# Re-timing of the projection, statistics, K-rotation and V-take steps, with layer statistics placed between the two row-max units

A Trainium2 kernel in raw Bass, reviewed for correctness before it was run.

## The reference

~~~python
import numpy as np
import jax
import jax.numpy as jnp
def _softmax(x, axis=-1):
    return jax.nn.softmax(x, axis=axis)
def _gelu(x):
    return jax.nn.gelu(x, approximate=True)
def _silu(x):
    return jax.nn.silu(x)
def _sigmoid(x):
    return jax.nn.sigmoid(x)
def _layernorm(x, axis=-1, eps=1e-05):
    m = jnp.mean(x, axis=axis, keepdims=True)
    v = jnp.var(x, axis=axis, keepdims=True)
    return (x - m) / jnp.sqrt(v + eps)
def _scatter_add(tgt, idx, src, axis=0):
    return tgt.at[idx].add(src)
def _segment_sum(src, seg, n):
    return jax.ops.segment_sum(src, seg, n)
kernel_name = 'mk_sandwich_d1_jaxref_r4_343e3b'
def setup_inputs(seed: int=0):
    np.random.seed(seed)
    _w = jnp.asarray
    def _L0_attn_setup():
        import jax, jax.numpy as jnp
        import numpy as np
        H = 16
        G = 4
        THETA = 10000.0
        def _rope(x, cos, sin):
            x0 = x[..., ::2]
            x1 = x[..., 1::2]
            r0 = x0 * cos - x1 * sin
            r1 = x0 * sin + x1 * cos
            return jnp.stack([r0, r1], axis=-1).reshape(x.shape)
        key = jax.random.key(seed)
        ks = jax.random.split(key, 5)
        B, S, D = (2, 512, 256)
        return {'x': jax.random.normal(ks[0], (B, S, D), jnp.float32), 'Wq': jax.random.normal(ks[1], (D, D), jnp.float32) * 0.02, 'Wk': jax.random.normal(ks[2], (D, D // G), jnp.float32) * 0.02, 'Wv': jax.random.normal(ks[3], (D, D // G), jnp.float32) * 0.02, 'Wo': jax.random.normal(ks[4], (D, D), jnp.float32) * 0.02}
    _L0_attn_in = _L0_attn_setup()
    def _L0_ffn_setup():
        import jax, jax.numpy as jnp
        import numpy as np
        THRESH_FACTOR = 0.7
        def ternary_quantize(w):
            delta = THRESH_FACTOR * jnp.mean(jnp.abs(w))
            return jnp.where(w > delta, 1.0, jnp.where(w < -delta, -1.0, 0.0)).astype(w.dtype)
        key = jax.random.key(seed)
        k1, k2, k3 = jax.random.split(key, 3)
        B, S, D_IN, D_OUT = (8, 1024, 256, 256)
        inp = {'input': jax.random.normal(k1, (B, S, D_IN), dtype=jnp.float32), 'weight': jax.random.normal(k2, (D_OUT, D_IN), dtype=jnp.float32) * (1.0 / np.sqrt(D_IN)), 'alpha': jnp.ones((1,), dtype=jnp.float32), 'bias': jax.random.normal(k3, (D_OUT,), dtype=jnp.float32) * (1.0 / np.sqrt(D_IN))}
        return inp
    _L0_ffn_in = _L0_ffn_setup()
    _d = {'L0_attn_x': _L0_attn_in['x'], 'L0_attn_Wq': _L0_attn_in['Wq'], 'L0_attn_Wk': _L0_attn_in['Wk'], 'L0_attn_Wv': _L0_attn_in['Wv'], 'L0_attn_Wo': _L0_attn_in['Wo'], 'L0_ffn_weight': _L0_ffn_in['weight'], 'L0_ffn_alpha': _L0_ffn_in['alpha'], 'L0_ffn_bias': _L0_ffn_in['bias']}
    _x0 = _d['L0_attn_x']
    _d['L0_attn_x'] = jax.random.normal(jax.random.fold_in(jax.random.key(seed), 1), (8, 1024, 256), dtype=_x0.dtype)
    del _x0
    return _d
def reference(L0_attn_x, L0_attn_Wq, L0_attn_Wk, L0_attn_Wv, L0_attn_Wo, L0_ffn_weight, L0_ffn_alpha, L0_ffn_bias):
    def _L0_attn_ref(x, Wq, Wk, Wv, Wo):
        import jax, jax.numpy as jnp
        import numpy as np
        H = 16
        G = 4
        THETA = 10000.0
        def _rope(x, cos, sin):
            x0 = x[..., ::2]
            x1 = x[..., 1::2]
            r0 = x0 * cos - x1 * sin
            r1 = x0 * sin + x1 * cos
            return jnp.stack([r0, r1], axis=-1).reshape(x.shape)
        B, S, D = x.shape
        hd = D // H
        Hkv = H // G
        q = x @ Wq
        k = x @ Wk
        v = x @ Wv
        k = jnp.repeat(k.reshape(B, S, Hkv, hd), G, axis=2)
        v = jnp.repeat(v.reshape(B, S, Hkv, hd), G, axis=2)
        inv = 1.0 / THETA ** (jnp.arange(0, D, 2, dtype=jnp.float32) / D)
        ang = jnp.arange(S, dtype=jnp.float32)[:, None] * inv[None, :]
        q = _rope(q, jnp.cos(ang)[None], jnp.sin(ang)[None])
        angk = ang[:, :hd // 2]
        k = _rope(k, jnp.cos(angk)[None, :, None, :], jnp.sin(angk)[None, :, None, :])
        q = q.reshape(B, S, H, hd).transpose(0, 2, 1, 3)
        k = k.transpose(0, 2, 1, 3)
        v = v.transpose(0, 2, 1, 3)
        scores = jnp.einsum('bhqd,bhkd->bhqk', q, k) / jnp.sqrt(jnp.float32(D))
        p = jax.nn.softmax(scores, axis=-1)
        o = jnp.einsum('bhqk,bhkd->bhqd', p, v)
        o = o.transpose(0, 2, 1, 3).reshape(B, S, D)
        return o @ Wo
    def _L0_ffn_ref(input, weight, alpha, bias):
        import jax, jax.numpy as jnp
        import numpy as np
        THRESH_FACTOR = 0.7
        def ternary_quantize(w):
            delta = THRESH_FACTOR * jnp.mean(jnp.abs(w))
            return jnp.where(w > delta, 1.0, jnp.where(w < -delta, -1.0, 0.0)).astype(w.dtype)
        w_ternary = ternary_quantize(weight)
        w_eff = w_ternary * alpha
        out = jnp.einsum('bsd,od->bso', input, w_eff) + bias
        return out
    x = L0_attn_x
    x = x + _layernorm(_L0_attn_ref(_layernorm(x, axis=-1), L0_attn_Wq, L0_attn_Wk, L0_attn_Wv, L0_attn_Wo), axis=-1)
    x = x + _layernorm(_L0_ffn_ref(_layernorm(x, axis=-1), L0_ffn_weight, L0_ffn_alpha, L0_ffn_bias), axis=-1)
    return x
_drawn_inputs = setup_inputs
def setup_inputs(seed=0):
    import zlib
    import numpy as np
    out = dict(_drawn_inputs(seed))
    spreads = {}
    factors = {'L0_attn_Wq': 3.738, 'L0_attn_Wk': 3.697, 'L0_ffn_bias': 8.0}
    for name, (base, spread) in spreads.items():
        noise = np.random.default_rng([zlib.crc32(name.encode()), seed]).standard_normal(out[name].shape)
        drawn = base * np.exp(spread * noise) if base else spread * noise
        out[name] = jnp.asarray(drawn.astype(out[name].dtype))
    for name, factor in factors.items():
        out[name] = (out[name] * factor).astype(out[name].dtype)
    return out
~~~

## The kernel before

This version passed the check below.

Parts that the change does not touch are left out, as marked.

~~~python
import concourse.bass as bass
from concourse import mybir
from contextlib import ExitStack
F32 = mybir.dt.float32
F16 = mybir.dt.float16
I32 = mybir.dt.int32
ALU = mybir.AluOpType
ACT = mybir.ActivationFunctionType
AX = mybir.AxisListType
P = 128
B, S, D = 8, 1024, 256
H, HKV = 16, 4
G = H // HKV
HD = D // H
NPAIR = HD // 2
HALF = S // 2
KT = S // P
ST = HALF // P
DT = D // P
EPS = 1e-5
THETA = 10000.0
SCALE = float(D) ** -0.5
THRESH = 0.7
QPARTS = (0, 0, 1)
KPARTS = (0, 1, 0)
NBLK = len(QPARTS)
PRODUCTS = ((0, 0), (0, 1), (1, 0))
KROWS = NBLK * HD
MROWS = 2
ROW_UNIT = 32768.0
EXPONENT = 0x7F800000
SROWS = KROWS + MROWS
SIDE = P // 2
NPH = H // 2
KVP = G // 2
JORDER = (0, 2, 1, 3)
RING = 3
PSLOTS = 4
LAG = 2
STEPS = HKV * KT
LEAD = 12
TURN = (-LEAD) % KT + 1
LAST = B - 1
NGROUP = 2 * HKV
FOLD = 2 * G * HALF // P
VCOLS = 2 * HD
PRO_ALONE = {11: [("XT", 0, 0), ("XT", 1, 0)], 12: [("XT", 0, 1), ("XT", 1, 1)], 14: [("K", 0)], 15: [("K", 1)],
             17: [("Q", 0, 0, 0)], 18: [("Q", 0, 0, 1)], 19: [("Q", 0, 1, 0)], 20: [("Q", 0, 1, 1)]}
PRO_EARLY = {11: [("XT", 0, 0), ("XT", 1, 0)], 12: [("XT", 0, 1), ("XT", 1, 1)], 17: [("K",)],
             19: [("Q", 0, 0)], 21: [("Q", 0, 1)]}
PRO = {0: [("XT", 0, 0)], 1: [("XT", 1, 0)], 2: [("XT", 0, 1)], 3: [("XT", 1, 1)],
       6: [("K",)], 16: [("Q", 0, 0)], 30: [("Q", 0, 1)]}
PRO1 = {0: [("V", 0)], 1: [("V", 1)], 2: [("V", 2)], 3: [("V", 3)],
        16: [("Q", 1, 0)], 30: [("Q", 1, 1)]}
PRO1_ALONE = {21: [("V", 0), ("V", 1)], 22: [("V", 2), ("V", 3)], 23: [("WT",)],
              25: [("Q", 1, 0, 0)], 26: [("Q", 1, 0, 1)], 27: [("Q", 1, 1, 0)], 28: [("Q", 1, 1, 1)]}
EPI = {8: [("WO", 0, 1)], 9: [("WO", 1, 1)], 10: [("WO", 2, 1)], 11: [("WO", 3, 1)],
       20: [("HT", 0)], 22: [("HT", 1)], 25: [("FF", 0, 2)], 27: [("FF", 2, 2)]}
EPI_ALONE = {8: [("WO", 0, 1)], 9: [("WO", 1, 1)], 10: [("WO", 2, 1)], 11: [("WO", 3, 1)],
             20: [("HT", 0), ("HT", 1)],
             25: [("FF", 0, 1)], 26: [("FF", 1, 1)], 27: [("FF", 2, 1)], 28: [("FF", 3, 1)]}
X_MOM_FIRST, X_MOM = (0, 1, 2, 5, 6, 7, 8, 8), (0, 0, 1, 1, 2, 2, 3, 3)
A_MOM, Y_MOM, F_MOM = (9, 10, 11, 12), (16, 16, 16, 16), (27, 27, 30, 30)
INVERT, SCALED = {22: 0, 4: -1}, {27: 0, 7: -1}
X_NORM_FIRST, X_NORM, A_NORM, Y_NORM, F_NORM = 9, 18, 13, 17, 31
ACT_SPLIT, BIAS = {21: 0, 23: 1}, {26: (0, 1), 28: (2, 3)}
X_LOAD_FIRST, X_LOAD, STORE, RES_LOAD = 13, 5, 3, 6
K_ROT, Q_ROT_FIRST, Q_ROT = 18, 22, 8
K_SWAP = 18
K_STAGE = 23
Q_STAGE, Q_LOAD, Q_LOAD_FIRST = 14, 16, 6
XT_JOBS = ((0, 0), (1, 0), (0, 1), (1, 1))
X_SPLIT_FIRST, X_SPLIT = {13: (0, 1, 2, 3)}, {1: (0,), 2: (1,), 3: (2,), 4: (3,)}
ALL = (0, 2)
Q_HALF = ("Q0", "Q1")
ROT_OPS = (3, 6, 6)
ROT_ALL = sum(ROT_OPS)
SPLIT_OPS = (2, 2, 2)
SPLIT_ALL = sum(SPLIT_OPS)
def rot_at(row, what):
    return row * ROT_ALL + {"K": 0, "Q0": 3, "Q1": 9}[what]
def split_at(row, what):
    return row * SPLIT_ALL + {"K": 0, "Q0": 2, "Q1": 4}[what]
JOIN_OPS = 8
SPLIT_ACT = DT
ACT_UNIT = 1024.0
X_UNIT = 1024.0
W_UNIT = 64.0
class Half:
    def __init__(self, b, qc, scores=True, maxima=STEPS, turned=range(1, HKV + 1), pro=None, pro1=None,
                 epi=None, late=None, rot=None, base=0, first=0, steps=STEPS, load_x=None, mom=None, flush=True,
                 after=()):
# ... lines 93 to 124 left out
                for job in self.jobs_behind(s, i):
                    self.place[job] = n
                    n += 1
        self.count = n
    def turns(self, s):
        return s % KT == TURN and s // KT + 1 in self.turned
    def jobs(self, s):
        out = [("MT", s // KT)] if self.turns(s) else []
        if self.pro is not None:
            out += (PRO_ALONE if self.alone else PRO_EARLY if self.early else PRO).get(s, [])
        if self.pro1 is not None:
            out += (PRO1 if self.scores else PRO1_ALONE if self.alone else {}).get(s, [])
        if self.epi is not None:
            out += (EPI_ALONE if self.alone else EPI).get(s, [])
        return out
    def values_at(self, s):
        return {3: ALL} if self.jobs_behind(s, 1) else {1: (0, 1), 3: (1, 2)}
    def jobs_behind(self, s, i):
        if i == 1 and self.scores:
            return [job for job in self.jobs(s) if job[0] != "MT"]
        if i == 3:
            return [job for job in self.jobs(s) if job[0] == "MT" or not self.scores]
        return []
    def ring_free(self, n):
        if n >= RING:
            return self.base + n - RING + 1
        return self.base - min(((count - n - 1) % RING for count in self.after), default=0)
    def done(self, *job):
        return self.base + self.place[job] + 1
def sandwich_kernel(nc, x, wq, wk, wv, wo, wf, alpha, bias, rope_q, rope_k, out):
    ctx = ExitStack()
    with ctx:
        def sb(name, shape, dt):
            return ctx.enter_context(nc.sbuf_tensor(name, shape, dt))
        def sem(name):
            return ctx.enter_context(nc.semaphore(name))
        q_rows = sb("q_rows", [P, 2, NPH, HALF], F16)
        k_rows = sb("k_rows", [P, HKV, S], F16)
        q_dram = nc.dram_tensor("q_stage_dram", (2, NBLK, HD, 2, NPH, HALF), F16, kind="Internal").ap()
        k_dram = nc.dram_tensor("k_stage_dram", (NBLK, HD, HKV, S), F16, kind="Internal").ap()
# ... lines 165 to 185 left out
        inv_dram = nc.dram_tensor("inv_sums_dram", (DT, 2 * G, HALF), F32, kind="Internal").ap()
# ... lines 187 to 222 left out
        ring = ctx.enter_context(nc.psum_tensor("ring", [P, RING, 512], F32))
        smax = ctx.enter_context(nc.psum_tensor("smax", [P, 2, 2, 512], F32))
        pv = ctx.enter_context(nc.psum_tensor("pv", [P, 512], F32))
# ... lines 226 to 353 left out
        def rotate_first_q(eng, h, r, op, done):
# ... lines 355 to 357 left out
            eng.wait_ge(ring_read, h.done("Q", 0, 1, 1))
            eng.tensor_tensor(rot_mul[:, 2 * r, :], even, cs[:, r, :], ALU.mult).then_inc(done, 1)
            eng.tensor_tensor(rot_mul[:, 2 * r + 1, :], odd, cs[:, 1 - r, :], ALU.mult).then_inc(done, 1)
            eng.wait_ge(done, 2)
            eng.tensor_tensor(rot_out[:, r, :], rot_mul[:, 2 * r, :], rot_mul[:, 2 * r + 1, :], op).then_inc(done, 1)
        def rotate_k(eng, h):
            own, other = rot_in[:, 0, 0, :], rot_in[:, 0, 1, :]
            eng.wait_ge(k_swapped, (h.pro + 1) * 4 * 16)
# ... lines 366 to 372 left out
        def rotate_q(eng, h, row, a):
            cs = cs_q[:, :, a * HALF:(a + 1) * HALF]
            even, odd = rot_in[:, 1, 0, :], rot_in[:, 1, 1, :]
            before = rot_at(row, Q_HALF[a])
            eng.wait_ge(ring_read, h.base)
            at_least(eng, rot_step, before)
            eng.tensor_tensor(rot_mul[:, 0, :], even, cs[:, 0, :], ALU.mult).then_inc(rot_step, 1)
# ... lines 380 to 386 left out
            eng.tensor_tensor(rot_out[:, 1, :], rot_mul[:, 2, :], rot_mul[:, 3, :],
                              ALU.add).then_inc(rot_step, 1)
        def split_k(eng, row, src):
            hi, lo = k_parts[:, 0, :], k_parts[:, 1, :]
            before = split_at(row, "K")
# ... lines 392 to 404 left out
        def split_x(eng, h, n):
# ... lines 406 to 408 left out
            before = (h.pro - 1) * len(XT_JOBS) + n
            eng.wait_ge(ring_read, h.done("XT", dt, c))
            eng.wait_ge(ring_full, h.base)
            eng.tensor_copy(hi, src).then_inc(x_high, 1)
# ... lines 413 to 424 left out
        def norm_attention(eng, nth):
            normalise(eng, act, act, st_a, ST, a_norm, nth, ST + 1)
            eng.wait_ge(res_loaded, (nth + 1) * 16)
            for t in range(ST):
                eng.wait_ge(a_norm, RAISED + nth * (ST + 1) + 2 + t)
                eng.tensor_tensor(res[:, t, :], res[:, t, :], act[:, t, :], ALU.add).then_inc(y_added, 1)
        def split_act(eng, h, nth, dt):
            eng.wait_ge(ring_read, h.done("HT", dt))
            eng.tensor_copy(act_parts[:, 0, dt, :], actT[:, dt, :]).then_inc(act_part, 1)
            eng.wait_ge(act_part, nth * DT + dt + 1)
            eng.tensor_tensor(act_parts[:, 1, dt, :], actT[:, dt, :], act_parts[:, 0, dt, :], ALU.subtract)\
               .then_inc(act_split, 1)
        def add_bias(eng, h, tiles):
            for t in tiles:
                eng.wait_ge(ring_read, h.done("FF", t, 1) if h.alone else h.done("FF", t // 2 * 2, 2))
                eng.tensor_tensor(act[:, t, :], act[:, t, :], bias_sb[:, :], ALU.add).then_inc(biased, 1)
        def norm_forward(eng, h, nth):
            normalise(eng, act, act, st_f, ST, f_norm, nth, ST + 2)
            if h.alone:
                for t in range(ST):
                    eng.wait_ge(f_norm, RAISED + nth * (ST + 2) + 2 + t)
                    eng.tensor_tensor(res[:, t, :], res[:, t, :], act[:, t, :], ALU.add).then_inc(last_added, 1)
                return
            eng.wait_ge(f_norm, RAISED + nth * (ST + 2) + ST + 1)
            eng.tensor_tensor(res[:, :, :], res[:, :, :], act[:, :, :], ALU.add).then_inc(f_norm, 1)
        def scale_heads(eng, h, pair):
            eng.wait_ge(inv_spread, (h.pair0 + pair + 1) * 16)
            if pair < 0:
                eng.wait_ge(ring_full, h.base)
            elif h.epi is not None:
                eng.wait_ge(ring_full, h.done("WO", ST - 1, 1))
            eng.tensor_tensor(attnT[:, pair % DT, :], pairs[:, pair % DT, :], inv_rows[:, pair % DT, :], ALU.mult)\
               .then_inc(divided, 1)
        def roots(eng, h, s):
# ... lines 459 to 461 left out
            if h.epi is not None:
                nth = h.epi[0] * 2 + h.epi[1]
                for at, st, mom, norm in ((A_NORM, st_a, a_mom, a_norm), (Y_NORM, st_y, y_mom, y_norm),
                                          (F_NORM, st_f, f_mom, f_norm)):
                    if s == at:
                        if h.alone:
                            eng.wait_ge(mom, (nth + 2) * ST + 2)
                        else:
                            join(eng, st, ST, mom, nth)
                        root(eng, st, ST, norm)
        def between(eng, h, s):
            if s in SCALED and (h.scores if SCALED[s] >= 0 else h.flush):
                scale_heads(eng, h, SCALED[s])
            if h.mom is not None and s == h.x_norm:
                normalise(eng, x_in, x_in, st_x, KT, x_norm, h.mom, KT + 1)
            if h.pro is not None:
                if s == K_ROT:
                    rotate_k(eng, h)
                    split_k(eng, h.pro, rot_out[:, 0, :])
                if s in h.x_split:
                    for n in h.x_split[s]:
                        split_x(eng, h, n)
            if h.rot is not None and s == Q_ROT:
                rotate_q(eng, h, *h.rot)
                split_q(eng, *h.rot)
            if h.pro1 is not None and s == 1 - LEAD:
                rotate_q(eng, h, h.pro1, 1)
                split_q(eng, h.pro1, 1)
                split_weights(eng)
            if h.epi is not None:
                nth = h.epi[0] * 2 + h.epi[1]
                if s == A_NORM:
                    norm_attention(eng, nth)
                if s == Y_NORM:
                    normalise(eng, act, res, st_y, ST, y_norm, nth, ST + 1)
                if s in ACT_SPLIT:
                    split_act(eng, h, nth, ACT_SPLIT[s])
                if s in BIAS:
                    add_bias(eng, h, BIAS[s])
                if s == F_NORM:
                    norm_forward(eng, h, nth)
        block = ctx.enter_context(nc.Block())
        @block.sync
        def _(eng):
            eng.sem_inc(stored, RAISED)
            eng.dma_start(x_in[:, :, :], x[0, :, :].rearrange("(t p) d -> p t d", p=P)).then_inc(x_loaded, 16)
            for dst, src in ((wk_in, wk), (wq_in, wq)):
                eng.dma_start(dst[:, :, :], src.rearrange("(t p) n -> p t n", p=P)).then_inc(w_loaded, 16)
            eng.dma_start(cs_k[:, :, :], rope_k).then_inc(proj_loaded, 16)
            eng.dma_start(wv_sb[:, :, :], wv.rearrange("(t p) n -> p t n", p=P)).then_inc(proj_loaded, 16)
            eng.dma_start(cs_q[:, :, :], rope_q.rearrange("c p s -> p c s")).then_inc(proj_loaded, 16)
            for dst, src in ((wf_in, wf), (wo_sb, wo)):
                eng.dma_start(dst[:, :, :], src.rearrange("(t p) n -> p t n", p=P)).then_inc(late_loaded, 16)
            eng.dma_start(bias_sb[:, :], bias.partition_broadcast(P)).then_inc(late_loaded, 16)
            eng.dma_start(alpha_sb[:, :], alpha.partition_broadcast(P)).then_inc(late_loaded, 16)
            def stage_q(b, qc):
                before = split_at(b, Q_HALF[qc])
                at_least(eng, q_loaded[qc], b * 16 * 2)
                for blk, part in enumerate(QPARTS):
                    eng.wait_ge(parts_step, before + 1 + part)
                    eng.dma_start(q_dram[qc, blk, :, :, :, :].rearrange("(e i) r h n -> (i r h) e n", e=2),
                                  q_parts[:, part, :, qc, :]).then_inc(q_staged[qc], 16)
            def load_first_q():
                eng.wait_ge(q_staged[0], 16 * NBLK)
                for heads_of, done in ((slice(0, KVP), q_first), (slice(KVP, NPH), q_loaded[0])):
                    for side in range(2):
                        eng.dma_start(q_rows[side * SIDE:side * SIDE + KROWS, 0, heads_of, :],
                                      q_dram[0, :, :, side, heads_of, :].rearrange("m d h n -> (m d) h n"))\
                           .then_inc(done, 16)
            def load_q(b, qc):
                eng.wait_ge(q_staged[qc], (b + 1) * 16 * NBLK)
                for side in range(2):
                    eng.dma_start(q_rows[side * SIDE:side * SIDE + KROWS, qc, :, :],
                                  q_dram[qc, :, :, side, :, :].rearrange("m d h n -> (m d) h n"))\
                       .then_inc(q_loaded[qc], 16)
            def stage_k(b):
                for g in range(HKV):
# ... lines 539 to 544 left out
            def swap_k(h):
                eng.wait_ge(ring_read, h.done("K", 1) if h.alone else h.done("K"))
                for tile in range(4):
                    own, other = tile * NPAIR * HKV, (tile ^ 1) * NPAIR * HKV
# ... lines 549 to 555 left out
            def load_x(b):
                eng.dma_start(x_in[:, :, :], x[bass.ds(b, 1), :, :]
                              .rearrange("a (t p) d -> p (a t) d", p=P)).then_inc(x_loaded, 16)
            def load_res(b, qc):
                eng.wait_ge(stored, RAISED + (b * 2 + qc) * 16)
                eng.dma_start(res[:, :, :], x[bass.ds(b, 1), qc * HALF:(qc + 1) * HALF, :]
                              .rearrange("a (t p) d -> p (a t) d", p=P)).then_inc(res_loaded, 16)
            def move_heads(h, g):
                eng.wait_ge(heads_read, h.group0 + g + 1)
                at_least(eng, heads_moved, (h.group0 + g) * 32)
                if g % 2 == 0:
# ... lines 567 to 581 left out
            def half(h):
# ... lines 583 to 589 left out
                for s in h.steps:
                    if s % KT == LAG and ((s > LAG and h.scores) or (s == LAG and h.flush)):
                        move_heads(h, s // KT - 1)
                    if h.late is not None and s == STORE:
                        lb, lq = h.late
                        eng.wait_ge(f_norm, RAISED + (lb * 2 + lq + 1) * (ST + 2))
                        eng.dma_start(out[lb, lq * HALF:(lq + 1) * HALF, :].rearrange("(t p) d -> p t d", p=P),
                                      res[:, :, :]).then_inc(stored, 16)
                    if h.epi is not None and s == RES_LOAD:
                        load_res(*h.epi)
                    if h.load_x is not None and h.pro is not None and s == h.x_load:
                        eng.wait_ge(ring_full, h.done("XT", 1, 1))
                        load_x(h.load_x)
                    if s in INVERT and (h.scores if INVERT[s] >= 0 else h.flush):
# ... lines 604 to 610 left out
                    if h.turns(s):
                        nxt = h.qc * HKV + s // KT + 1
                        qc, g = nxt // HKV % 2, nxt % HKV
                        eng.wait_ge(ring_read, h.done("MT", s // KT))
                        for side in range(2):
                            eng.dma_start(q_rows[side * SIDE + KROWS:side * SIDE + SROWS, qc, g * KVP:(g + 1) * KVP, :],
                                          max_rows[side * MROWS * KVP * ST:(side + 1) * MROWS * KVP * ST, nxt % 2, :])\
                               .then_inc(max_loaded, 16)
                    if h.scores and h.qc == 1 and s % KT == 0 and s > 0 and h.b is not LAST:
                        eng.wait_ge(ring_full, h.done("ST", s - 1, G - 1))
                        take_k(h.b + 1, s // KT - 1)
                    if h.pro is not None and s == K_SWAP:
# ... lines 623 to 625 left out
                    if h.epi is not None and s == STEPS - 1 and h.alone:
                        eb, eq = h.epi
                        for t in range(ST):
                            at = eq * HALF + t * P
                            eng.wait_ge(last_added, t + 1)
                            eng.dma_start(out[eb, at:at + P, :], res[:, t, :]).then_inc(stored, 16)
                if h.alone and h.pro is not None:
                    eng.wait_ge(consts, CONSTS)
# ... lines 634 to 639 left out
            schedule(half, eng)
            eng.wait_ge(stored, RAISED + (2 * B - 1 + ST) * 16)
        @block.gpsimd
        def _(eng):
# ... lines 644 to 650 left out
                                  pattern=[[-1, P]], channel_multiplier=1).then_inc(consts, 1)
            eng.memset(ones[:, :], 1.0).then_inc(consts, 1)
            eng.memset(m_half[:, :], -0.5).then_inc(consts, 1)
            eng.memset(zeros[:, :, :], 0.0).then_inc(consts, 1)
            eng.memset(k_rows[:, :, :], -ROW_UNIT).then_inc(consts, 1)
            eng.memset(v_cols[:, :, :, :], 1.0).then_inc(consts, 1)
            eng.wait_ge(consts, CONSTS)
            def take_v(h, b, g):
                eng.tensor_copy(v_cols[:, g, :, :].rearrange("p k (c v) -> p k c v", v=2)[:, :, :, 0], v_next[:, :, g * HD:(g + 1) * HD])\
                   .then_inc(v_ready, 1)
            def half(h):
                for s in h.steps:
                    if h.scores and h.flush and h.qc == 0 and s == 3:
                        eng.wait_ge(pv_step, h.group0 * KT)
                        take_v(h, h.b, HKV - 1)
                    if h.scores and h.qc == 1 and s % KT == 3 and s > KT and h.b is not LAST:
                        g = s // KT - 1
                        eng.wait_ge(pv_step, (h.group0 + g + 1) * KT)
                        take_v(h, h.b + 1, g)
                    if h.alone and h.pro is not None and s == Q_ROT_FIRST:
                        rotate_first_q(eng, h, 1, ALU.add, rot_other)
                        eng.wait_ge(ring_read, h.done("V", 3))
                        for g in range(HKV):
                            take_v(h, 0, g)
                    roots(eng, h, s)
                    if h.alone and h.pro is not None and s == h.x_norm:
                        eng.wait_ge(normed, 4)
                        eng.tensor_tensor(units[:, :], norms[:, :], m_half[:, 0:2], ALU.pow).then_inc(rooted, 1)
                    if not h.alone:
                        between(eng, h, s)
            def prepare(at):
                eng.wait_ge(late_loaded, 4 * 16)
            schedule(half, eng, prepare)
        @block.scalar
        def _(eng):
# ... lines 686 to 698 left out
            def move(dst, src, unit=1.0):
                eng.activation(dst, src, ACT.Copy, scale=unit).then_inc(ring_read, 1)
            def columns(part):
                return (part[0] * HALF // 2, (part[0] + 1) * HALF // 2) if part else (0, HALF)
            def half(h):
                n = 0
                for s in h.steps:
# ... lines 706 to 711 left out
                    for i, j in enumerate(JORDER):
                        if h.scores:
                            eng.wait_ge(ring_full, h.done("ST", s, j))
                            eng.activation(probs[:, s % PSLOTS, j, :], ring[:, n % RING, :], ACT.Exp,
                                           scale=score_unit).then_inc(ring_read, 1)
                            n += 1
                        n = copy_jobs(h, h.jobs_behind(s, i), n)
            def copy_jobs(h, jobs, n):
                for job in jobs:
                    kind, a = job[0], job[1:]
                    src = ring[:, n % RING, :]
                    eng.wait_ge(ring_full, h.done(*job))
                    if kind == "MT":
                        par = (a[0] + 1) % 2
# ... lines 726 to 746 left out
                    elif kind == "HT":
                        eng.activation(actT[:, a[0], :], src, ACT.Copy, scale=ACT_UNIT).then_inc(ring_read, 1)
                    elif kind == "WO":
                        eng.wait_ge(f_norm, RAISED + (h.epi[0] * 2 + h.epi[1]) * (ST + 2))
                        move(act[:, a[0], :], src[:, 0:D])
                    elif kind == "FF":
                        eng.activation(act[:, a[0]:a[0] + a[1], :].rearrange("p t n -> p (t n)"), src[:, 0:a[1] * D],
                                       ACT.Copy, scale=alpha_unit[:, 0:1])\
                           .then_inc(ring_read, 1)
                    n += 1
                return n
            def read_heads(h, g):
                nth = h.group0 + g
                eng.wait_ge(pv_step, (nth + 1) * KT)
                at_least(eng, heads_moved, (nth - 1) * 32)
                eng.activation(heads[:, g % 2, :], pv[:, :], ACT.Copy).then_inc(heads_read, 1)
            schedule(half, eng, prepare)
        @block.tensor
        def _(eng):
# ... lines 766 to 777 left out
            def prepare(at):
                eng.wait_ge(ring_read, at)
            def maxima(h, g, part, side, c):
                nth = h.group0 + g
                at = h.qc * HKV + g
                qc, kv, row = at // HKV % 2, at % HKV, h.b + at // NGROUP
                if part == 0 and side == 1 and c == 0:
                    if h.scores or kv > 0:
                        eng.wait_ge(q_loaded[qc], (row + 1) * 16 * 2)
                    else:
                        eng.wait_ge(q_first, 16 * 2)
# ... lines 789 to 842 left out
            def projections(h, jobs, n):
                for job in jobs:
# ... lines 845 to 889 left out
                    elif kind == "Q":
                        eng.wait_ge(w_parted, 2)
                        eng.wait_ge(x_parted, (h.pro1 if a[0] else h.pro) * len(XT_JOBS))
                        at = a[0] * HALF
                        for k, (xm, wm) in enumerate(PRODUCTS):
# ... lines 895 to 912 left out
                    elif kind == "HT":
                        eng.wait_ge(y_norm, RAISED + (h.epi[0] * 2 + h.epi[1] + 1) * (ST + 1))
                        for t in range(ST):
                            mm = eng.transpose(dst[:, t * P:(t + 1) * P],
                                               act[:, t, a[0] * P:(a[0] + 1) * P], ident[:, :])
                    elif kind == "WO":
                        eng.wait_ge(divided, (h.epi[0] * 2 + h.epi[1] + 1) * 2)
                        for dt in range(DT):
                            mm = eng.matmul(dst[:, 0:D], attnT[:, dt, a[0] * P:(a[0] + 1) * P],
                                            wo_sb[:, dt, :], start=(dt == 0), stop=(dt == DT - 1))
                    elif kind == "FF":
                        eng.wait_ge(act_split, (h.epi[0] * 2 + h.epi[1] + 1) * SPLIT_ACT)
                        for t in range(a[1]):
                            for k in range(2 * DT):
# ... lines 927 to 935 left out
        def _(eng):
# ... lines 937 to 951 left out
            def measure_weights():
                eng.wait_ge(summed, 1)
                eng.tensor_reduce(norms[:, 0:1], smax[:, 1, 0, 0:D], AX.X, ALU.max).then_inc(normed, 1)
                eng.tensor_reduce(norms[:, 1:2], smax[:, 1, 1, 0:HKV * HD], AX.X, ALU.max).then_inc(normed, 1)
                eng.wait_ge(normed, 2)
                eng.tensor_scalar(norms[:, :], norms[:, :], NORM_LEAST, None, ALU.max).then_inc(normed, 2)
            def scale_weights():
                eng.wait_ge(rooted, 1)
# ... lines 960 to 977 left out
                eng.tensor_scalar(alpha_unit[:, :], alpha_sb[:, :], 1.0 / ACT_UNIT, None, ALU.mult)\
                   .then_inc(alpha_scaled, 1)
                eng.wait_ge(w_prep, 1)
                eng.tensor_scalar(delta[:, 0:1], smax[:, 0, 1, 0:1], 1.0 / (D * D), THRESH, ALU.mult, ALU.mult)\
                   .then_inc(w_prep, 1)
                eng.wait_ge(w_prep, 2)
                eng.tensor_scalar(delta[:, 1:2], delta[:, 0:1], -1.0, None, ALU.mult).then_inc(w_prep, 1)
                eng.wait_ge(w_prep, 3)
                eng.tensor_scalar(wf_tern[:, :, :], wf_in[:, :, :], delta[:, 0:1], None, ALU.is_gt)\
                   .then_inc(w_prep, 1)
                eng.tensor_scalar(wf_neg[:, :, :], wf_in[:, :, :], delta[:, 1:2], None, ALU.is_lt)\
                   .then_inc(w_prep, 1)
                eng.wait_ge(w_prep, 5)
                eng.tensor_tensor(wf_tern[:, :, :], wf_tern[:, :, :], wf_neg[:, :, :], ALU.subtract)\
                   .then_inc(w_prep, 1)
            def moments(src, st, mom, t, tiles):
                for i in range(t, t + tiles):
                    eng.bn_stats(st[0][:, i, :], src[:, i, :]).then_inc(mom, 1)
            def join_here(st, n, mom, nth):
                bn, mv, nm, ve = st[:4]
                at = (nth + 1) * n
                eng.wait_ge(mom, at)
                for i in range(n):
                    eng.bn_aggr(mv[:, i, :], bn[:, i, :]).then_inc(mom, 1)
                eng.wait_ge(mom, at + n)
                eng.tensor_scalar(nm[:, :], mv[:, :, 0], -1.0, None, ALU.mult).then_inc(mom, 1)
                eng.tensor_scalar(ve[:, :], mv[:, :, 1], EPS, None, ALU.add).then_inc(mom, 1)
            def due(s, when):
                return (when.index(s), when.count(s)) if s in when else None
            def reduce_max(h, g, unit):
                eng.wait_ge(max_full, (h.group0 + g) * G * ST + unit + 1)
                side, at = 1 - unit % 2, (1 - unit % 2) * KVP * ST + unit // 2
                eng.tensor_reduce(row_max[:, g % 2, at:at + 1],
                                  smax[:, side, :, :].rearrange("p c n -> p (c n)"),
                                  AX.X, ALU.max).then_inc(max_read, 1)
            def invert(h, pair):
                eng.wait_ge(heads_moved, (h.pair0 + pair + 1) * 2 * 32)
                eng.reciprocal(inv_sums[:, pair % DT, :], sums[:, pair % DT, :]).then_inc(inverted, 1)
            def split_max(h, g):
                nth, par = h.group0 + g, g % 2
                eng.wait_ge(max_read, (nth + 1) * G * ST)
                if h.scores:
                    eng.wait_ge(ring_full, h.done("MT", g - 3) if g >= 3 else h.base)
                m1, m2 = max_parts[:, par, :, 0, :], max_parts[:, par, :, 1, :]
                rows = row_max[:, par, :].rearrange("p (r n) -> p r n", r=2)
                eng.scalar_tensor_tensor(m1, rows, 1.0 / ROW_UNIT, zeros[:, :, :], ALU.mult, ALU.add).then_inc(max_split, 1)
                eng.wait_ge(max_split, nth * 2 + 1)
                eng.scalar_tensor_tensor(m2, rows, 1.0 / ROW_UNIT, m1, ALU.mult, ALU.subtract).then_inc(max_split, 1)
            def half(h):
                if h.epi is not None:
                    nth_epi = h.epi[0] * 2 + h.epi[1]
                for s in h.steps:
                    g, part = (s + LEAD) // KT, (s + LEAD) % KT
                    if s < h.maxima:
                        if part == 0:
                            at_least(eng, max_split, (h.group0 + g - 1) * 2)
                        reduce_max(h, g, 2 * part)
                        reduce_max(h, g, 2 * part + 1)
                        if part == KT - 1:
                            split_max(h, g)
                    if s in INVERT and (h.scores if INVERT[s] >= 0 else h.flush):
                        invert(h, INVERT[s])
                    if h.mom is not None:
                        if now := due(s, h.x_mom):
                            if now[0] == 0:
                                eng.wait_ge(x_loaded, (h.mom + 1) * 16)
                                eng.wait_ge(x_norm, RAISED + h.mom * (KT + 1))
                            moments(x_in, st_x, x_mom, *now)
                    if h.pro is not None and h.alone:
                        if s == h.x_norm - 1:
                            square_weights()
                        if s == h.x_norm:
                            measure_weights()
                            between(eng, h, s)
                            scale_weights()
                            prepare_forward()
                        if s == Q_ROT_FIRST:
                            rotate_first_q(eng, h, 0, ALU.subtract, rot_first)
                            rotate_first_k(eng, probs[:, 0, :, :], probs[:, 0, 2, :])
                            split_k(eng, 0, probs[:, 0, 2, :])
                            eng.wait_ge(rot_first, 3)
                            eng.wait_ge(rot_other, 3)
                            eng.sem_inc(rot_step, ROT_OPS[1])
                            split_q(eng, 0, 0)
                    if h.epi is not None:
                        if h.alone:
                            between(eng, h, s)
                        if now := due(s, A_MOM):
                            if now[0] == 0:
                                eng.wait_ge(a_norm, RAISED + nth_epi * (ST + 1))
                            eng.wait_ge(ring_read, h.done("WO", sum(now) - 1, 1))
                            moments(act, st_a, a_mom, *now)
                            if h.alone and sum(now) == ST:
                                join_here(st_a, ST, a_mom, nth_epi)
                        if now := due(s, Y_MOM):
                            if now[0] == 0:
                                eng.wait_ge(y_norm, RAISED + nth_epi * (ST + 1))
                            for t in range(now[0], sum(now)):
                                eng.wait_ge(y_added, nth_epi * ST + t + 1)
                                moments(res, st_y, y_mom, t, 1)
                            if h.alone and sum(now) == ST:
                                join_here(st_y, ST, y_mom, nth_epi)
                        if now := due(s, F_MOM):
                            eng.wait_ge(biased, nth_epi * ST + sum(now))
                            if now[0] == 0:
                                eng.wait_ge(f_norm, RAISED + nth_epi * (ST + 2))
                            moments(act, st_f, f_mom, *now)
                            if h.alone and sum(now) == ST:
                                join_here(st_f, ST, f_mom, nth_epi)
            schedule(half, eng)
WARM = 18
WARM_AT = {2: 44, 12: 38, 22: 16}
NORM_LEAST = 1e-30
ENTRY_MOST = 724.0
RAISED = 1
CONSTS = 9
WP_TURNED = 7
def rope_tables():
    import numpy as np
    inv = 1.0 / THETA ** (np.arange(0, D, 2, dtype=np.float32) / np.float32(D))
    ang = np.arange(S, dtype=np.float32)[None, :] * inv.astype(np.float32)[:, None]
    cs = np.stack([np.cos(ang), np.sin(ang)]).astype(np.float32)
    q = cs.reshape(2, NPH, 2, NPAIR, S).transpose(0, 3, 2, 1, 4).reshape(2, P, S)
    c, sn = (cs[i, :NPAIR].reshape(NPAIR, 2, HALF).transpose(1, 0, 2) for i in range(2))
# ... lines 1102 to 1106 left out
_INS = ["L0_attn_x", "L0_attn_Wq", "L0_attn_Wk", "L0_attn_Wv", "L0_attn_Wo", "L0_ffn_weight",
        "L0_ffn_alpha", "L0_ffn_bias"]
def kernel(**inputs):
# ... lines 1110 to 1115 left out
    args = [nc.dram_tensor(n, a.shape, F32, kind="ExternalInput").ap() for n, a in arrays.items()]
    out = nc.dram_tensor("out_0", (B, S, D), F32, kind="ExternalOutput").ap()
# ... lines 1118 to 1121 left out
~~~

## The change

The change spreads the side work of each half over steps where the tensor engine already has an extra job. The vector engine then does its `bn_stats` between the two row-max reductions of a step, as many as `ROOM` allows for that job. XT, K, Q and V projections, the moments, `RES_LOAD`, `X_LOAD`, the K swap, rotation and staging, and the V takes move to match. The arithmetic stays the same. All statistics are gathered into one `statistics(h, s, first, last)` routine.

~~~diff
--- before.py
+++ after.py
@@ -45,33 +45,35 @@
 FOLD = 2 * G * HALF // P
 VCOLS = 2 * HD
 PRO_ALONE = {11: [("XT", 0, 0), ("XT", 1, 0)], 12: [("XT", 0, 1), ("XT", 1, 1)], 14: [("K", 0)], 15: [("K", 1)],
              17: [("Q", 0, 0, 0)], 18: [("Q", 0, 0, 1)], 19: [("Q", 0, 1, 0)], 20: [("Q", 0, 1, 1)]}
-PRO_EARLY = {11: [("XT", 0, 0), ("XT", 1, 0)], 12: [("XT", 0, 1), ("XT", 1, 1)], 17: [("K",)],
-             19: [("Q", 0, 0)], 21: [("Q", 0, 1)]}
-PRO = {0: [("XT", 0, 0)], 1: [("XT", 1, 0)], 2: [("XT", 0, 1)], 3: [("XT", 1, 1)],
-       6: [("K",)], 16: [("Q", 0, 0)], 30: [("Q", 0, 1)]}
-PRO1 = {0: [("V", 0)], 1: [("V", 1)], 2: [("V", 2)], 3: [("V", 3)],
-        16: [("Q", 1, 0)], 30: [("Q", 1, 1)]}
+PRO_EARLY = {13: [("XT", 0, 0), ("XT", 1, 0)], 14: [("XT", 0, 1), ("XT", 1, 1)], 19: [("K",)],
+             21: [("Q", 0, 0)], 24: [("Q", 0, 1)]}
+PRO = {2: [("XT", 0, 0)], 3: [("XT", 1, 0)], 4: [("XT", 0, 1)], 5: [("XT", 1, 1)],
+       15: [("Q", 0, 0)], 16: [("K",)], 30: [("Q", 0, 1)]}
+PRO1 = {5: [("V", 0)], 6: [("V", 1)], 7: [("V", 2)], 16: [("V", 3)],
+        15: [("Q", 1, 0)], 30: [("Q", 1, 1)]}
 PRO1_ALONE = {21: [("V", 0), ("V", 1)], 22: [("V", 2), ("V", 3)], 23: [("WT",)],
               25: [("Q", 1, 0, 0)], 26: [("Q", 1, 0, 1)], 27: [("Q", 1, 1, 0)], 28: [("Q", 1, 1, 1)]}
 EPI = {8: [("WO", 0, 1)], 9: [("WO", 1, 1)], 10: [("WO", 2, 1)], 11: [("WO", 3, 1)],
        20: [("HT", 0)], 22: [("HT", 1)], 25: [("FF", 0, 2)], 27: [("FF", 2, 2)]}
 EPI_ALONE = {8: [("WO", 0, 1)], 9: [("WO", 1, 1)], 10: [("WO", 2, 1)], 11: [("WO", 3, 1)],
              20: [("HT", 0), ("HT", 1)],
              25: [("FF", 0, 1)], 26: [("FF", 1, 1)], 27: [("FF", 2, 1)], 28: [("FF", 3, 1)]}
-X_MOM_FIRST, X_MOM = (0, 1, 2, 5, 6, 7, 8, 8), (0, 0, 1, 1, 2, 2, 3, 3)
-A_MOM, Y_MOM, F_MOM = (9, 10, 11, 12), (16, 16, 16, 16), (27, 27, 30, 30)
+X_MOM_FIRST, X_MOM = (0, 1, 2, 3, 4, 5, 6, 7), (5, 5, 6, 6, 7, 7, 8, 8)
+A_MOM, Y_MOM, F_MOM = (9, 10, 11, 11), (15, 15, 16, 16), (27, 27, 30, 30)
 INVERT, SCALED = {22: 0, 4: -1}, {27: 0, 7: -1}
-X_NORM_FIRST, X_NORM, A_NORM, Y_NORM, F_NORM = 9, 18, 13, 17, 31
+X_NORM_FIRST, X_NORM, A_NORM, Y_NORM, F_NORM = 8, 18, 12, 17, 31
 ACT_SPLIT, BIAS = {21: 0, 23: 1}, {26: (0, 1), 28: (2, 3)}
-X_LOAD_FIRST, X_LOAD, STORE, RES_LOAD = 13, 5, 3, 6
-K_ROT, Q_ROT_FIRST, Q_ROT = 18, 22, 8
-K_SWAP = 18
-K_STAGE = 23
+X_LOAD_FIRST, X_LOAD, STORE, RES_LOAD = 15, 6, 3, 10
+K_ROT, Q_ROT_FIRST, Q_ROT = 28, 22, 8
+K_SWAP = 22
+K_STAGE = 31
 Q_STAGE, Q_LOAD, Q_LOAD_FIRST = 14, 16, 6
+V_TAKEN = {19: (0, 1), 27: (2,)}
+ROOM = {"Q": 2, "K": 2, "V": 1, "WO": 1, "FF": 1}
 XT_JOBS = ((0, 0), (1, 0), (0, 1), (1, 1))
-X_SPLIT_FIRST, X_SPLIT = {13: (0, 1, 2, 3)}, {1: (0,), 2: (1,), 3: (2,), 4: (3,)}
+X_SPLIT_FIRST, X_SPLIT = {15: (0, 1, 2, 3)}, {3: (0,), 4: (1,), 5: (2,), 6: (3,)}
 ALL = (0, 2)
 Q_HALF = ("Q0", "Q1")
 ROT_OPS = (3, 6, 6)
 ROT_ALL = sum(ROT_OPS)
@@ -136,8 +138,10 @@
             out += (PRO1 if self.scores else PRO1_ALONE if self.alone else {}).get(s, [])
         if self.epi is not None:
             out += (EPI_ALONE if self.alone else EPI).get(s, [])
         return out
+    def between_units(self, s):
+        return max((ROOM.get(job[0], 0) for job in self.jobs_behind(s, 1)), default=0)
     def values_at(self, s):
         return {3: ALL} if self.jobs_behind(s, 1) else {1: (0, 1), 3: (1, 2)}
     def jobs_behind(self, s, i):
         if i == 1 and self.scores:
@@ -474,11 +478,8 @@
                 scale_heads(eng, h, SCALED[s])
             if h.mom is not None and s == h.x_norm:
                 normalise(eng, x_in, x_in, st_x, KT, x_norm, h.mom, KT + 1)
             if h.pro is not None:
-                if s == K_ROT:
-                    rotate_k(eng, h)
-                    split_k(eng, h.pro, rot_out[:, 0, :])
                 if s in h.x_split:
                     for n in h.x_split[s]:
                         split_x(eng, h, n)
             if h.rot is not None and s == Q_ROT:
@@ -497,8 +498,12 @@
                 if s in ACT_SPLIT:
                     split_act(eng, h, nth, ACT_SPLIT[s])
                 if s in BIAS:
                     add_bias(eng, h, BIAS[s])
+            if h.pro is not None and s == K_ROT:
+                rotate_k(eng, h)
+                split_k(eng, h.pro, rot_out[:, 0, :])
+            if h.epi is not None:
                 if s == F_NORM:
                     norm_forward(eng, h, nth)
         block = ctx.enter_context(nc.Block())
         @block.sync
@@ -662,12 +667,12 @@
                 for s in h.steps:
                     if h.scores and h.flush and h.qc == 0 and s == 3:
                         eng.wait_ge(pv_step, h.group0 * KT)
                         take_v(h, h.b, HKV - 1)
-                    if h.scores and h.qc == 1 and s % KT == 3 and s > KT and h.b is not LAST:
-                        g = s // KT - 1
-                        eng.wait_ge(pv_step, (h.group0 + g + 1) * KT)
-                        take_v(h, h.b + 1, g)
+                    if h.scores and h.qc == 1 and s in V_TAKEN and h.b is not LAST:
+                        for g in V_TAKEN[s]:
+                            eng.wait_ge(pv_step, (h.group0 + g + 1) * KT)
+                            take_v(h, h.b + 1, g)
                     if h.alone and h.pro is not None and s == Q_ROT_FIRST:
                         rotate_first_q(eng, h, 1, ALU.add, rot_other)
                         eng.wait_ge(ring_read, h.done("V", 3))
                         for g in range(HKV):
@@ -989,11 +994,8 @@
                    .then_inc(w_prep, 1)
                 eng.wait_ge(w_prep, 5)
                 eng.tensor_tensor(wf_tern[:, :, :], wf_tern[:, :, :], wf_neg[:, :, :], ALU.subtract)\
                    .then_inc(w_prep, 1)
-            def moments(src, st, mom, t, tiles):
-                for i in range(t, t + tiles):
-                    eng.bn_stats(st[0][:, i, :], src[:, i, :]).then_inc(mom, 1)
             def join_here(st, n, mom, nth):
                 bn, mv, nm, ve = st[:4]
                 at = (nth + 1) * n
                 eng.wait_ge(mom, at)
@@ -1001,10 +1003,42 @@
                     eng.bn_aggr(mv[:, i, :], bn[:, i, :]).then_inc(mom, 1)
                 eng.wait_ge(mom, at + n)
                 eng.tensor_scalar(nm[:, :], mv[:, :, 0], -1.0, None, ALU.mult).then_inc(mom, 1)
                 eng.tensor_scalar(ve[:, :], mv[:, :, 1], EPS, None, ALU.add).then_inc(mom, 1)
-            def due(s, when):
-                return (when.index(s), when.count(s)) if s in when else None
+            def due(s, when, first, last):
+                at = when.index(s) if s in when else 0
+                return range(at + min(first, when.count(s)), at + min(last, when.count(s)))
+            def statistics(h, s, first, last):
+                if h.mom is not None:
+                    for t in due(s, h.x_mom, first, last):
+                        if t == 0:
+                            eng.wait_ge(x_loaded, (h.mom + 1) * 16)
+                            eng.wait_ge(x_norm, RAISED + h.mom * (KT + 1))
+                        eng.bn_stats(st_x[0][:, t, :], x_in[:, t, :]).then_inc(x_mom, 1)
+                if h.epi is None:
+                    return
+                nth = h.epi[0] * 2 + h.epi[1]
+                for t in due(s, A_MOM, first, last):
+                    if t == 0:
+                        eng.wait_ge(a_norm, RAISED + nth * (ST + 1))
+                    eng.wait_ge(ring_read, h.done("WO", t, 1))
+                    eng.bn_stats(st_a[0][:, t, :], act[:, t, :]).then_inc(a_mom, 1)
+                    if h.alone and t == ST - 1:
+                        join_here(st_a, ST, a_mom, nth)
+                for t in due(s, Y_MOM, first, last):
+                    if t == 0:
+                        eng.wait_ge(y_norm, RAISED + nth * (ST + 1))
+                    eng.wait_ge(y_added, nth * ST + t + 1)
+                    eng.bn_stats(st_y[0][:, t, :], res[:, t, :]).then_inc(y_mom, 1)
+                    if h.alone and t == ST - 1:
+                        join_here(st_y, ST, y_mom, nth)
+                for t in due(s, F_MOM, first, last):
+                    if t == 0:
+                        eng.wait_ge(f_norm, RAISED + nth * (ST + 2))
+                    eng.wait_ge(biased, nth * ST + t + 1)
+                    eng.bn_stats(st_f[0][:, t, :], act[:, t, :]).then_inc(f_mom, 1)
+                    if h.alone and t == ST - 1:
+                        join_here(st_f, ST, f_mom, nth)
             def reduce_max(h, g, unit):
                 eng.wait_ge(max_full, (h.group0 + g) * G * ST + unit + 1)
                 side, at = 1 - unit % 2, (1 - unit % 2) * KVP * ST + unit // 2
                 eng.tensor_reduce(row_max[:, g % 2, at:at + 1],
@@ -1023,28 +1057,27 @@
                 eng.scalar_tensor_tensor(m1, rows, 1.0 / ROW_UNIT, zeros[:, :, :], ALU.mult, ALU.add).then_inc(max_split, 1)
                 eng.wait_ge(max_split, nth * 2 + 1)
                 eng.scalar_tensor_tensor(m2, rows, 1.0 / ROW_UNIT, m1, ALU.mult, ALU.subtract).then_inc(max_split, 1)
             def half(h):
-                if h.epi is not None:
-                    nth_epi = h.epi[0] * 2 + h.epi[1]
                 for s in h.steps:
                     g, part = (s + LEAD) // KT, (s + LEAD) % KT
+                    room = h.between_units(s)
                     if s < h.maxima:
                         if part == 0:
                             at_least(eng, max_split, (h.group0 + g - 1) * 2)
                         reduce_max(h, g, 2 * part)
+                        statistics(h, s, 0, room)
                         reduce_max(h, g, 2 * part + 1)
                         if part == KT - 1:
                             split_max(h, g)
+                    else:
+                        statistics(h, s, 0, room)
                     if s in INVERT and (h.scores if INVERT[s] >= 0 else h.flush):
                         invert(h, INVERT[s])
-                    if h.mom is not None:
-                        if now := due(s, h.x_mom):
-                            if now[0] == 0:
-                                eng.wait_ge(x_loaded, (h.mom + 1) * 16)
-                                eng.wait_ge(x_norm, RAISED + h.mom * (KT + 1))
-                            moments(x_in, st_x, x_mom, *now)
-                    if h.pro is not None and h.alone:
+                    if h.alone and h.epi is not None:
+                        between(eng, h, s)
+                    statistics(h, s, room, KT)
+                    if h.alone and h.pro is not None:
                         if s == h.x_norm - 1:
                             square_weights()
                         if s == h.x_norm:
                             measure_weights()
@@ -1058,33 +1091,8 @@
                             eng.wait_ge(rot_first, 3)
                             eng.wait_ge(rot_other, 3)
                             eng.sem_inc(rot_step, ROT_OPS[1])
                             split_q(eng, 0, 0)
-                    if h.epi is not None:
-                        if h.alone:
-                            between(eng, h, s)
-                        if now := due(s, A_MOM):
-                            if now[0] == 0:
-                                eng.wait_ge(a_norm, RAISED + nth_epi * (ST + 1))
-                            eng.wait_ge(ring_read, h.done("WO", sum(now) - 1, 1))
-                            moments(act, st_a, a_mom, *now)
-                            if h.alone and sum(now) == ST:
-                                join_here(st_a, ST, a_mom, nth_epi)
-                        if now := due(s, Y_MOM):
-                            if now[0] == 0:
-                                eng.wait_ge(y_norm, RAISED + nth_epi * (ST + 1))
-                            for t in range(now[0], sum(now)):
-                                eng.wait_ge(y_added, nth_epi * ST + t + 1)
-                                moments(res, st_y, y_mom, t, 1)
-                            if h.alone and sum(now) == ST:
-                                join_here(st_y, ST, y_mom, nth_epi)
-                        if now := due(s, F_MOM):
-                            eng.wait_ge(biased, nth_epi * ST + sum(now))
-                            if now[0] == 0:
-                                eng.wait_ge(f_norm, RAISED + nth_epi * (ST + 2))
-                            moments(act, st_f, f_mom, *now)
-                            if h.alone and sum(now) == ST:
-                                join_here(st_f, ST, f_mom, nth_epi)
             schedule(half, eng)
 WARM = 18
 WARM_AT = {2: 44, 12: 38, 22: 16}
 NORM_LEAST = 1e-30
~~~

## The check

The check is the build for the chip, then a run in the instruction-level simulator with its race detector on. The run must end, and the outputs must be finite and agree with the reference within bounds. The ways it can end:

A. it passes
B. a data race: two accesses to the same memory (SBUF, PSUM or DRAM) that nothing orders, a PSUM bank conflict among them
C. a semaphore race: a wait that different increments can meet, or an increment or clear that is not ordered with a wait and can change what the wait sees
D. deadlock or hang: instructions wait on each other for ever, whether the build finds the cycle, the simulator stops, or the run times out
E. NaN or inf turns up in an output or on the way
F. wrong values: finite, but they differ from the reference by more than the check allows
G. a read of memory that was never written or still holds another tile's data, or an access out of bounds
H. the build refuses the kernel: no space, an operand or instruction that the hardware rules do not allow, or a check of the builder such as low-precision accumulation
I. the chip stops the program with an error

## The review, before the run

The arithmetic does not change, so the risk is ordering. Several accesses were ordered only by the step at which they happened, and those steps have moved. Some of the helper code is not shown.

**Statistics split.** `due` returns `range(at + min(first, count), at + min(last, count))`. The calls `(0, room)` and `(room, KT)` cover each tile exactly once, since no count exceeds 2. The `bn_stats` increment totals per half are unchanged: 8 for x and 4 each for a, y and f. In the alone half `jobs_behind(s, 1)` is empty, so `room` is 0. `join_here` still runs at `t == ST - 1`. Safe.

**Deadlock.**
- Vector step 11, t=3, waits for WO 3 only after both max reads of that step. Tensor can reach WO 3 without it.
- Vector step 15 waits for `y_added` from gpsimd step 12. That needs `a_mom` from step 11 and `res_loaded` from sync step 10.
- Vector step 30 waits for `biased`. `add_bias` at step 28 now precedes `rotate_k`, so the K swap does not hold it up.
- Sync step 31 (`K_STAGE`) waits for gpsimd step 28, which waits for the swap at sync step 22.

No cycle found.

**K path.** The rotation count before K of row b+1 is 15(b+1), reached by Q1 of row b at step 8. The order K, Q0, Q1 is kept. The scalar rewrite of `rot_in[:, 0]` at step 16 follows the old rotation through `x_parted` and the K matmul. Safe.

**x path.** XT runs at 2 to 5, and `load_x` at 6 waits for `h.done("XT", 1, 1)`. Moments follow in the next half at 5 to 8, and the norm at 18. `split_x` still waits for `ring_full` at `h.base`. Safe.

**res.** `load_res` at step 10 still waits for `stored`, and gpsimd waits for `res_loaded` at 12. Safe.

**V path: least trust.** In half (b, 1), scalar copies V jobs 0 to 3 of batch b+1 into `v_next`. They now run at steps 5, 6, 7 and 16. Four jobs for eight token tiles point to two tiles per job. `take_v` reads `v_next[:, :, g * HD:(g + 1) * HD]`, which is every token tile, so each take needs V 3.

The only wait before a take is `eng.wait_ge(pv_step, (h.group0 + g + 1) * KT)`. Previously V 3 was at step 3. The wait for g=0 meant PV of step 7, which depends on an exp issued after V 3 on scalar, so it ordered the copy as well.

Now g=0 is taken at step 19, after V 3 at 16, but it still waits only for PV of step 7. With `LAG = 2`, tensor issues that PV around step 9, long before V 3. For g=1 the wait is PV of step 15, issued in tensor step 17. By then tensor has refilled V 3's ring slot and so has waited for its read. That orders g=1, but `for g in V_TAKEN[s]` takes g=0 first.

Could something earlier on gpsimd order g=0?
- Its latest useful wait is for `y_mom` at step 17. Vector finishes that at step 16, after the second max unit.
- Let V 3 be ring entry v. The step-16 scores behind it are v+1 and v+2.
- `ring_free(n)` requires reads only through n-3. Tensor at v+2 therefore knows of v-1, the exp just before V 3.
- Entry v is first covered by the first score of step 17.
- The x norm at step 18 depends on moments from step 8.

The chain stops one scalar instruction short, or more. There is no `ring_read` wait for `h.done("V", 3)` here, although the alone half has one.

In simulated time the copy probably finishes first, because two normalisations precede the take. Values would then be right. A detector that follows semaphore order would still report scalar's write of `v_next` against gpsimd's read.

**PSUM banks, shapes, numerics.** Tensor and scalar both use `jobs_behind`, so ring order agrees even at steps 5 and 13, where MT shares the step. Operand shapes and dtypes are unchanged.

Chances: A 0.28, B 0.57, C 0.03, D 0.06, E 0.01, F 0.02, G 0.02, H 0.005, I 0.005.

Forecast: B

## The result

The version failed with a data race.

~~~text
RaceCondition: Single-core race (core 0)
READ(v_next) without proper synchronization with prior op WRITE(v_next) which is Activation instruction #245, but this READ is only synchronized with Activation instructions through #243.
Prior Instruction I-3854 : ACT Activation wait:S[v_ready]>=4 out=[dt.float32@v_next_set+384:[[512, 128], [1, 128]]] in=[dt.float32@ring_set+512:[[1536, 128], [1, 128]], 0, 0.0009765625, 0] func=ActivationFunctionType.Copy  update:S[ring_read]++1
Current Instruction I-1428 :  PL TensorCopy wait:S[pv_step]>=40 out=[dt.float32@v_cols_set:[[1024, 128], [2, 128]]] in=[dt.float32@v_next_set:[[512, 128], [64, 8], [1, 16]]]  update:S[v_ready]++1
~~~

## The repair

A later version passed the same check. Against the failing version:

~~~diff
--- before.py
+++ after.py
@@ -663,18 +663,19 @@
             def take_v(h, b, g):
                 eng.tensor_copy(v_cols[:, g, :, :].rearrange("p k (c v) -> p k c v", v=2)[:, :, :, 0], v_next[:, :, g * HD:(g + 1) * HD])\
                    .then_inc(v_ready, 1)
             def half(h):
                 for s in h.steps:
                     if h.scores and h.flush and h.qc == 0 and s == 3:
                         eng.wait_ge(pv_step, h.group0 * KT)
                         take_v(h, h.b, HKV - 1)
                     if h.scores and h.qc == 1 and s in V_TAKEN and h.b is not LAST:
+                        eng.wait_ge(ring_read, h.done("V", 3))
                         for g in V_TAKEN[s]:
                             eng.wait_ge(pv_step, (h.group0 + g + 1) * KT)
                             take_v(h, h.b + 1, g)
                     if h.alone and h.pro is not None and s == Q_ROT_FIRST:
                         rotate_first_q(eng, h, 1, ALU.add, rot_other)
                         eng.wait_ge(ring_read, h.done("V", 3))
                         for g in range(HKV):
                             take_v(h, 0, g)
                     roots(eng, h, s)
~~~

## Why

**Fault.** The change moves the fourth V job from step 3 to step 16, in `16: [("V", 3)]`. It moves the takes to `V_TAKEN = {19: (0, 1), 27: (2,)}`. The wait before each take stays as it was: `eng.wait_ge(pv_step, (h.group0 + g + 1) * KT)`. That wait never named the V copy. It ordered it only because the copy stood early enough in scalar's stream.

**Reading the message.** The read waits for `S[pv_step]>=40`. With `KT = 8`, `group0 + g + 1` is 5. The input starts at offset 0 of `v_next`, so g is 0 and `group0` is 4. That is the `qc == 1` half of batch 0, taking head group 0 of the next batch.

The read pattern `[[512, 128], [64, 8], [1, 16]]` covers all eight token tiles. The write at `v_next_set+384` is 128 wide, so it fills tiles 6 and 7 of 64 columns each. That is the fourth V job.

**Before.** The count for g=0 is complete when the PV of step 7 is done, and that PV needs the exps of step 7. Scalar ran `("V", 3)` at step 3, ahead of those exps. Waiting for `pv_step` therefore also waited for all four V copies.

**After.**
- `("V", 0)`, `("V", 1)` and `("V", 2)` run at steps 5, 6 and 7, each behind i=1. The last exps of step 7 come after them, so the same wait still covers them.
- `("V", 3)` runs at step 16, after the exps of step 7. The PV of step 7 says nothing about it.
- The take at step 19 is therefore released without any edge from that copy. It is later only by step number, and a step number does not order two engines.

The detector says the same. The read is known to follow Activation instructions through #243, and the write is #245. Other chains, such as the moments and the ring, bring gpsimd some knowledge of scalar, but not as far as this copy.

**The other takes.** For g=1 the wait covers the exps of step 15, which also precede V 3. By that chain alone it is not ordered either. The ring reuse may order it, but the tensor loop that would show this is left out. For g=2 at step 27 the wait covers the exps of step 23, which come after V 3. The g=3 take in the next half waits for every PV of this half. Both are ordered.

**Repair.** One line does the work: `eng.wait_ge(ring_read, h.done("V", 3))`, placed before the loop over `V_TAKEN[s]`. The V 3 copy carries `update:S[ring_read]++1`, and `done` gives that job's position plus one. The wait is met only after the copy has completed.

It cures the fault with a real edge from the writer to the reader. It covers g=0 and g=1 at step 19 and is redundant at step 27. The alone half already had the same wait before its own takes.

The wait closes no cycle. The V 3 copy waits for `v_ready>=4`, which the takes of the earlier batch supply. The repaired version passed.

The `statistics` regrouping, the later K rotation, `ROOM` and the moved loads are unchanged by the repair and have no part in the failure.

**Not settled.** The evidence does not say whether #244 is the exp before V 3 or a separate wait instruction. It does not say which chain supplies #243. It also does not show whether the bytes read were stale in this run.

## On a chip

The hazard is real on a chip. If gpsimd's copy ran before scalar's, `v_cols` would take the last two token tiles of an older V, and the outputs would be wrong with no error. This rests on the Trainium skill's "Trainium Architecture — The Big Picture", which says engines synchronise only through semaphores, and on the code; no run shows how often the copy would lose.

## The review in hindsight

The review chose B and named the buffer, both engines and the missing wait. The deciding step was asking what the old `pv_step` wait had implied: "The wait for g=0 meant PV of step 7, which depends on an exp issued after V 3 on scalar, so it ordered the copy as well." It then checked the new step 16 against that chain and found the implication gone. It also pointed at the alone half, which already had the `ring_read` wait that the repair adds.

Two claims are firmer than the evidence. "The chain stops one scalar instruction short" does not match the numbers plainly: the message gives #243 against #245. It agrees only if #244 is a wait rather than the exp before V 3. The statement that ring reuse orders g=1 also leans on tensor code that is left out. Neither affects the forecast.

## What to carry to other kernels

When a producer is moved to a later step, list every consumer of its buffer and check which semaphore orders each one. A wait on something else may have covered the producer only because it came earlier in that engine's stream. Follow the wait back to the last instruction it proves finished on the producing engine, and compare that with the producer's new place. A later step number on another engine gives no order; check that the consumer waits for a count that cannot be reached before the producer has finished.
